# A change to a kernel

A Trainium2 kernel in raw Bass. Each change is traced through the code before it is run; then its result is given, and at the end why.

## The inputs

From the reference program:

~~~python
kernel_name = 'mk_gnn_resnorm_d4_gnn_r64_7ea764'
~~~

The reference program's inputs, by name, type and shape:

~~~text
x: float32 [50000, 96]
src: int32 [25000]
dst: int32 [25000]
edge_attr_17: float32 [25000, 17]
L0_gnn_W1: float32 [96, 17]
L0_gnn_b1: float32 [96]
L0_gnn_W2: float32 [96, 96]
L0_gnn_b2: float32 [96]
L0_gnn_Ws: float32 [96, 96]
L0_gnn_bs: float32 [96]
L0_gnn_Wn: float32 [96, 96]
L0_gnn_bn: float32 [96]
L3_gnn_W1: float32 [96, 96]
L3_gnn_b1: float32 [96]
L3_gnn_W2: float32 [96, 96]
L3_gnn_b2: float32 [96]
L3_gnn_prelu_a: float32 [96]
~~~

## The kernel

This version passes the check below. Parts that the changes do not touch are left out, as marked.

~~~python
from contextlib import ExitStack
import concourse.bass as bass
import numpy as np
from concourse import mybir
fp32 = mybir.dt.float32
bf16 = mybir.dt.bfloat16
i32 = mybir.dt.int32
ALU = mybir.AluOpType
ACT = mybir.ActivationFunctionType
AXX = mybir.AxisListType.X
N, E, D, ED = 50000, 25000, 96, 17
P = 128
U = 4
NT = -(-E // P)
GE = P * U
NGP = NT // U
NI = NGP
GF = E // GE
REST = E - GF * GE
CH = NT // 2
PAD = 65000.0
BIG = 1 << 20
TR = P * NT
LO = 256
HP = 98
NODES = HP * 2 * LO
MAGIC = 12582912.0
MF = 8
F_IN, F_OUT, F_SSTART, F_PD, F_L1 = range(5)
R_KEY, R_COL, R_CE, R_L1, R_CR, R_IC, R_OWN = range(7)
RG = 7
RO = 3
RA, RB, RW, RM = 2, 3, 2, 4
LAG = 12
HALF, FIRST = 25, 2
RECORDS_AT, SUMS_AHEAD = NGP, 3
# ... lines 37 to 42 stand in the diff
LOT_SENT = {"smooth": tuple((p, 0) for p in range(1, 16)) + ((15, 49),) * 2, "conv1": ((0, 49),) * 2}
LOT_LOADED = {"smooth": tuple((p, 42) for p in range(15)) + ((15, 12), (15, 24)), "conv1": ((0, 8), (0, 20))}
AHEAD = 60
EPS = 1e-5
GD = U * D
NP_ = 125
NJ = N // NP_
ZROWS = LO
K1, K2 = 10, 16
BETA = 0.9
THETA = BETA ** K1 + 0.1 * sum(BETA ** i for i in range(K1))
KAP = 1.0 + 0.1 / THETA
ROOTS = {
    "x1": (1.0, EPS),
    "x2": (1.0 + EPS / KAP ** 2, (EPS / KAP) ** 2),
    "x3": (1.0 + EPS * (KAP ** 2 + EPS) / (2 * KAP) ** 2, EPS ** 3 / (2 * KAP) ** 2),
    "twice": (1.0 + EPS / 4, EPS ** 2 / 4),
}
def slots_of(flat):
    return flat.rearrange("(g p u) -> p g u", p=P, u=U)
def by_group(x):
    return x.rearrange("p (g u) -> p g u", u=U)
def rows_of(table, g):
    return table[g * GE:(g + 1) * GE, :].rearrange("(p u) d -> p (u d)", u=U)
class Signal:
    def __init__(self, sem, first):
        self.sem, self.at = sem, first
class Chain:
    def __init__(self, eng, sem):
        self.eng, self.sem, self.n = eng, sem, 0
    def __call__(self, instruction):
        self.n += 1
        instruction.then_inc(self.sem, 1)
        self.eng.wait_ge(self.sem, self.n)
class Tail:
    def __init__(self, prog, s):
        nc = prog.nc
        self.p, self.nc = prog, nc
        nodes, slots = [("nodes", n) for n in range(NJ // U)], [("slots", n) for n in range(NGP)]
        self.jobs = nodes[:AHEAD] + slots + nodes[AHEAD:]
        self.count = len(self.jobs)
        def tmp(n, shape):
            return s.enter_context(nc.sbuf_tensor(f"tail_{n}", shape, fp32))
        self.X = tmp("x", [P, GD])
        self.xt = [tmp(f"xt{k}", [D, GE]) for k in range(2)]
        self.up, self.down = tmp("up", [D, GE]), tmp("down", [D, GE])
        self.Y = [tmp(f"y{k}", [P, GD]) for k in range(2)]
        self.H = tmp("h", [P, GD])
        self.stat, self.mv = tmp("stat", [P, U * 6]), tmp("mv", [P, U * 2])
        self.sc, self.of = ([tmp(f"{n}{k}", [P, U]) for k in range(2)] for n in ("sc", "of"))
        self.mean = tmp("mean", [P, U])
        names = ("landed", "lifted", "rect1", "rect2", "merged1", "merged2", "h1_kept", "h1_stored", "inner", "stats",
                 "rooted", "inverted", "normed")
        (self.landed, self.lifted, self.rect1, self.rect2, self.merged1, self.merged2, self.h1_kept, self.h1_stored,
         self.inner, self.stats, self.rooted, self.inverted, self.normed) = (prog.sem(f"tail_{n}") for n in names)
        self.stored = [prog.sem(f"tail_stored{k}") for k in range(2)]
# ... lines 99 to 151 left out
    def seen(self, eng, n, offset):
# ... lines 153 to 155 left out
        stepped = self.p.shared("pass_stepped")
# ... lines 157 to 161 left out
    def h1_before(self, n):
        return sum(self.slots(k) for k in range(n))
# ... lines 164 to 304 left out
class Program:
    def __init__(self, nc, ctx, ins, out):
        self.nc, self.ctx, self.i, self.out = nc, ctx, ins, out
        self.counters, self.fresh, self.locals = {}, [], []
        self.filled = [self.sem(f"group_filled{r}") for r in range(RG)]
        self.groups = 0
    def sem(self, name):
        return self.ctx.enter_context(self.nc.semaphore(name))
# ... lines 313 to 320 left out
    def shared(self, name, dma=False, pool_dma=False):
        if name not in self.counters:
            self.counters[name] = Signal(self.sem(name), 0 if pool_dma else 16 if dma else 1)
            if not pool_dma:
                self.fresh.append(self.counters[name])
        return self.counters[name]
# ... lines 327 to 330 left out
    def fills(self, q):
        return self.filled[(self.groups + q) % RG]
    def full(self, q):
        return 16 * U * ((self.groups + q) // RG + 1)
    def dram(self, name, shape, dt=fp32):
        return self.nc.dram_tensor(name, shape, dt).ap()
    def build(self):
# ... lines 338 to 395 left out
        self.lot_in, self.lot_out = ([self.sem(f"lot_{n}{k}") for k in range(2)] for n in ("in", "out"))
# ... lines 397 to 521 left out
    def count_edges(self):
# ... lines 523 to 526 left out
        with ExitStack() as s:
# ... lines 528 to 577 left out
            def _(pool):
# ... lines 579 to 601 left out
                for t in range(NT):
# ... lines 603 to 609 left out
                    if t % U == 0 and g >= RG:
                        pool.wait_ge(self.fills(g), self.full(g - RG))
# ... lines 612 to 614 left out
                    ).then_inc(self.fills(g), 16)
# ... lines 616 to 658 left out
            def _(dve):
# ... lines 660 to 719 left out
                def gate(n):
                    dve.wait_ge(G["product"], n + 1)
                    dve.wait_ge(self.fills(n), self.full(n))
# ... lines 723 to 918 left out
    def node_records(self):
        nc = self.nc
        with ExitStack() as s:
            def tmp(name, shape, dt=fp32):
                return s.enter_context(nc.sbuf_tensor(name, shape, dt))
            M = 2 * LO
            deg = [tmp(f"deg{k}", [HP, M]) for k in range(2)]
            cum, end, place, mask = (tmp(n, [HP, M]) for n in ("cum", "end", "place", "mask"))
# ... lines 927 to 950 left out
            def _(dve):
# ... lines 952 to 954 left out
                for k in range(2):
# ... lines 956 to 961 left out
                    link(nc.vector.tensor_scalar(end[:, :], cum[:, :], off[:, 0:1], -1.0, ALU.add, ALU.add))
                    link(nc.vector.tensor_single_scalar(mask[:, :], deg[k][:, :], 0.5, op=ALU.is_gt))
                    if k == 0:
                        link(nc.vector.scalar_tensor_tensor(out=place[:, :], in0=end[:, :], scalar=float(ZROWS),
# ... lines 966 to 968 left out
                    else:
                        link(nc.vector.tensor_mul(record[:, :, F_PD], end[:, :], mask[:, :]))
                    link(nc.vector.tensor_copy(record[:, :, (F_OUT, F_IN)[k]], deg[k][:, :]))
                    if k == 0:
                        link(nc.vector.scalar_tensor_tensor(out=record[:, :, F_SSTART], in0=end[:, :], scalar=1.0,
                                                            in1=deg[k][:, :], op0=ALU.add, op1=ALU.subtract))
                dve.sem_inc(made, 1)
            @block.sync
            def _(sp):
                sp.wait_ge(made, 1)
                sp.dma_start(self.meta.rearrange("(p m) f -> p (m f)", p=HP),
                             record[:, :, :].rearrange("p m f -> p (m f)")).then_inc(stored, 16)
                sp.wait_ge(stored, 16)
    def prepare(self):
        nc, i = self.nc, self.i
        T = self.T
        rows_in = self.XM[:, :].rearrange("p (t c) -> p t c", c=D + MF)
        with ExitStack() as s:
            def tmp(name, shape, dt=fp32):
                return s.enter_context(nc.sbuf_tensor(name, shape, dt))
            ms, md = tmp("meta_s", [P, NT, MF]), rows_in[:, :, D:D + MF]
            halves = slice(0, HALF * U), slice(HALF * U, NT)
            work = [[tmp(f"work{k}{n}", [P, h.stop - h.start])[:, :] for n in range(9)] for k, h in enumerate(halves)]
            record, row = tmp("edge_record", [P, NT, MF]), tmp("record_row", [P, NT], i32)
            blank = tmp("blank_record", [TR + U - E, MF])
            xt = [tmp(f"prep_xt{k}", [D + 2, GE]) for k in range(2)]
            at_ = [tmp(f"prep_at{k}", [D, GE]) for k in range(2)]
            MR = 3
            masks = [tmp(f"prep_mask{k}", [D, GE], bf16) for k in range(MR)]
            stat = tmp("prep_stat", [P, U * 6])
            mv = tmp("prep_mv", [P, U * 2])
            mean = [tmp(f"prep_mean{k}", [P, U]) for k in range(2)]
            sc, of = ([tmp(f"prep_{n}{k}", [P, 2 * U]) for k in range(2)] for n in ("scale", "shift"))
            S = {n: self.local(f"prep_{n}") for n in (
                "blanked", "made", "inner", "const", "roots", "rooted", "scanned", "stepped", "acopied", "aadded",
                "astats", "arooted", "ascaled", "anormed", "astored", "blank_stored", "joined")}
            masked = [self.local(f"prep_masked{k}") for k in range(MR)]
            cont = tmp("cont_s", [P, NT], bf16)
            none = tmp("none_s", [1, 1], bf16)
            seg = tmp("seg_c", [P, NT]), tmp("seg_e", [P, NT])
            got, after = ms, record
            key = got[:, :, R_KEY]
            got_in, linked = self.local("order_landed"), self.local("order_linked")
            def cols(x, g):
                return x[:, g * GD:(g + 1) * GD]
            def own(g):
                return rows_in[:, g * U:(g + 1) * U, 0:D]
            def by_row(x):
                return x.rearrange("p (u d) -> p u d", d=D)
            def scattered(eng):
                for q in range(3 * NGP - RG, 3 * NGP):
                    eng.wait_ge(self.fills(q), self.full(q))
            stage = s.enter_context(ExitStack())
            block = stage.enter_context(nc.Block())
            @block.gpsimd
            def _(pool):
                self.start(pool)
                for k, (index, of, into) in enumerate(((self.src_i, self.meta, ms), (self.dst_i, self.both_t, rows_in))):
                    if k:
# ... lines 1028 to 1035 stand in the diff
                                in_offset=bass.IndirectOffsetOnAxis(ap=index[:, t:t + 1], axis=0),
                            ).then_inc(self.fills(q), 16)
                pool.wait_ge(S["blank_stored"], 16)
                for g in range(NGP):
# ... lines 1040 to 1046 stand in the diff
                            out=self.rec[0:TR, :], out_offset=bass.IndirectOffsetOnAxis(ap=row[:, t:t + 1], axis=0),
                            in_=record[:, t, :], in_offset=None, bounds_check=TR - 1,
                            oob_is_err=False).then_inc(self.fills(q), 16)
                scattered(pool)
            @block.sync
            def _(sp):
                sp.wait_ge(S["blanked"], 1)
                sp.dma_start(self.rec[E:TR + U, :], blank[:, :]).then_inc(S["blank_stored"], 16)
                with nc.allow_non_contiguous_dma(reason="eight numbers of each row"):
                    sp.dma_start(self.both_t[:, D:D + MF], self.meta[0:N, :]).then_inc(S["joined"], 16)
                def load_mask(g):
                    if g >= MR:
                        sp.wait_ge(S["scanned"], g - MR + 1)
                    sp.dma_start(masks[g % MR][:, :], self.mask_d[g * GE:(g + 1) * GE].partition_broadcast(D)
                                 ).then_inc(masked[g % MR], 16)
                def order_in():
                    scattered(sp)
                    for to, k in ((got, 0), (after, 1)):
                        sp.dma_start(to[:, :, :].rearrange("p (g u) f -> p g (u f)", u=U),
                                     self.rec[k:k + TR, :].rearrange("(g p u) f -> p g (u f)", p=P, u=U)).then_inc(got_in, 16)
                def order_out():
                    sp.wait_ge(linked, 1)
                    with nc.allow_non_contiguous_dma(reason="four numbers of each partition"):
                        sp.dma_start(slots_of(self.mask_s[1:TR + 1]), by_group(cont[:, :])).then_inc(self.order_masked, 16)
                with nc.allow_non_contiguous_dma(reason="one number"):
                    sp.dma_start(self.mask_s[0:1].rearrange("(p u) -> p u", p=1), none[:, :]).then_inc(self.order_masked, 16)
                for g in range(NGP + 5):
                    if g < NGP:
                        load_mask(g)
                    if g == RECORDS_AT:
                        order_in()
                    if g == RECORDS_AT + 4:
                        order_out()
                    m = g - 5
                    if 0 <= m < NGP:
                        sp.wait_ge(S["anormed"], m + 1)
                        sp.dma_start(rows_of(self.x1t, m), cols(T, m)).then_inc(S["astored"], 16)
                        sp.dma_start(by_row(rows_of(self.tab2, m)), own(m)).then_inc(S["astored"], 16)
                sp.wait_ge(S["astored"], 32 * NGP)
            @block.tensor
            def _(pe):
                def turn_messages(g):
                    if g >= 2:
                        pe.wait_ge(S["scanned"], g - 1)
                    for u in range(U):
                        last = nc.tensor.transpose(self.bank[g % 2][0:D, u:GE:U], T[:, (g * U + u) * D:(g * U + u + 1) * D],
                                                   self.ident[:, :])
                    return last
                def turn_own(g):
                    q = NGP + g
                    pe.wait_ge(self.fills(q), self.full(q))
                    if g >= 2:
                        pe.wait_ge(S["acopied"], g - 1)
                    for u in range(U):
                        last = nc.tensor.transpose(self.bank[2 + g % 2][0:D, u * P:(u + 1) * P],
                                                   rows_in[:, g * U + u, 0:D], self.ident[:, :])
# ... lines 1103 to 1122 left out
            def _(act):
                a_ = nc.scalar
                def root(n, r, second, spread, done):
# ... lines 1126 to 1129 left out
                    a_.activation(sc[k][0:r, U:2 * U], var, ACT.Sqrt, bias=self.eps[second][0:r, :],
                                  scale=ROOTS[second][0]).then_inc(done, 1)
# ... lines 1132 to 1159 left out
            def _(dve):
# ... lines 1161 to 1186 left out
                def sums(g):
                    dve.wait_ge(S["stepped"], g + 3)
                    x = cols(T, g)
                    link(v.scalar_tensor_tensor(out=by_row(x), in0=by_row(self.bank[4 + g % 2][:, 0:GD]), scalar=0.0,
                                                in1=own(g), op0=ALU.max, op1=ALU.add))
# ... lines 1192 to 1208 left out
                for g in range(NGP + 3):
                    if g in (0, FIRST):
                        part = g // FIRST
                        landed = NGP + (NGP if part else HALF)
                        for q in range(landed - RG, landed):
                            dve.wait_ge(self.fills(q), self.full(q))
# ... lines 1215 to 1233 left out
            done, self.locals = self.locals, []
            @block.gpsimd
            def _(pool):
                for handle in done:
# ... lines 1238 to 1251 left out
        self.locals = done
# ... lines 1253 to 1265 left out
        dve.sem_inc(S["roots"], 1)
        link(v.memset(record[:, h, :], 0.0))
        link(v.tensor_single_scalar(fl, self.src_f[:, h], float(N), op=ALU.is_lt))
        link(v.tensor_add(rank, ms[:, h, F_SSTART], self.cnt[:, h]))
        link(v.scalar_tensor_tensor(out=rank, in0=rank, scalar=float(-BIG), in1=fl, op0=ALU.add, op1=ALU.mult))
        link(v.tensor_scalar(row[:, h], rank, float(BIG), None, ALU.add))
        link(v.tensor_single_scalar(fl, ms[:, h, F_IN], 0.5, op=ALU.is_gt))
        link(v.tensor_scalar(b, ms[:, h, F_L1], float(TR - ZROWS), None, ALU.add))
        link(v.tensor_copy(self.first_i[:, h], b))
        link(v.tensor_tensor(out=a, in0=ms[:, h, F_PD], in1=b, op=ALU.subtract))
        link(v.tensor_mul(a, a, fl))
        link(v.tensor_add(a, a, b))
        link(v.tensor_copy(self.l3[:, h], a))
        for k in range(2):
            link(v.scalar_tensor_tensor(out=b, in0=fl, scalar=float((2 + k) * TR), in1=a, op0=ALU.mult, op1=ALU.add))
            link(v.tensor_copy(self.l2[k][:, h], b))
        link(v.tensor_scalar(b, self.src_f[:, h], float(N - 1), float(TR), ALU.min, ALU.add))
        link(v.tensor_tensor(out=a, in0=ms[:, h, F_PD], in1=b, op=ALU.subtract))
        link(v.tensor_mul(a, a, fl))
        link(v.tensor_tensor(out=record[:, h, R_OWN], in0=a, in1=b, op=ALU.add))
        link(v.tensor_single_scalar(fl, md[:, h, F_OUT], 0.5, op=ALU.is_gt))
        link(v.tensor_scalar(a, md[:, h, F_L1], float(TR - ZROWS), None, ALU.add))
        link(v.tensor_tensor(out=a, in0=a, in1=md[:, h, F_PD], op=ALU.subtract))
        link(v.tensor_mul(a, a, fl))
        link(v.tensor_tensor(out=self.own2[:, h], in0=a, in1=md[:, h, F_PD], op=ALU.add))
        link(v.tensor_copy(record[:, h, R_KEY], self.src_f[:, h]))
        link(v.tensor_copy(record[:, h, R_COL], md[:, h, F_PD]))
        link(v.tensor_copy(record[:, h, R_L1], md[:, h, F_L1]))
        dve.wait_ge(S["rooted"], part + 1)
        link(v.reciprocal(self.dinv_e[:, h], ra))
        link(v.reciprocal(self.dinv_d[:, h], rb))
        link(v.tensor_single_scalar(self.root_d[:, h], rb, 1.0 / 9.0, op=ALU.mult))
        link(v.tensor_tensor(out=self.both[:, h], in0=self.dinv_d[:, h], in1=self.root_d[:, h], op=ALU.add))
        link(v.tensor_copy(record[:, h, R_IC], rc))
        link(v.reciprocal(re, re))
        link(v.tensor_single_scalar(record[:, h, R_CR], re, BETA, op=ALU.mult))
        link(v.reciprocal(rd, rd))
        link(v.tensor_copy(record[:, h, R_CE], rd))
    def passes(self, name, mode):
        nc, i = self.nc, self.i
        K = {"power": K1, "smooth": K2}.get(mode, 1)
        power, smooth, conv = mode == "power", mode == "smooth", mode in ("conv1", "conv2")
        out_rows = mode == "conv2"
        looped = not conv
        tables = {"power": self.tab1, "smooth": self.tab2}.get(mode)
        table_at = 2 * TR if smooth else ZROWS
        first = {"power": self.x1t[:, :], "smooth": self.tab2[0:2 * TR, :], "conv1": self.x3t, "conv2": self.h1t}[mode]
        index0 = {"power": self.col_i, "smooth": self.first_i}.get(mode, self.l3)
        later = self.l1 if power else self.l2
        segments = self.mask_s if power else self.mask_d
        before = {"power": self.col_c, "smooth": self.dinv_e}[mode] if looped else None
        names = ("scaled", "stepped", "scanned", "summed", "made", "ready", "kept", "inner", "stats", "rooted",
                 "inverted", "normed", "copied", "active")
        sig = {n: self.shared(f"pass_{n}") for n in names}
        (scaled, stepped, scanned, summed, made, ready, kept, inner, stats, rooted, inverted, normed, copied,
         active) = (sig[n] for n in names)
# ... lines 1322 to 1328 stand in the diff
        final = K - 1
        steps_of = NGP + (5 if conv else 1)
        late = 1 if conv else 0
        def back_at(g):
            return g + 2 if g + 2 < NGP else g + 1
        def backs(g):
            return [j for j in range(max(0, g - 2), min(g, NGP)) if back_at(j) == g]
        def updated(g):
            return [j for j in range(max(0, g - 3), min(g, NGP)) if back_at(j) + 1 == g]
        def step(eng, p, g):
            eng.wait_ge(stepped.sem, stepped.at + p * steps_of + g + 1)
        def step_back(eng, q):
            step(eng, q // NGP, back_at(q % NGP))
        def group(x, g):
            return x[:, g * GD:(g + 1) * GD]
        def a_bank(q):
            return self.bank[q % RA]
        def b_bank(q):
            return self.bank[RA + q % RB]
        def tile(b, t):
            return b[:, t % U * D:(t % U + 1) * D]
        def stores_before(r, n):
            return len(range(r, n, RO))
        with ExitStack() as s:
            def tmp(n, shape, dt=fp32):
                return s.enter_context(nc.sbuf_tensor(f"{name}_{n}", shape, dt))
            G = [tmp(f"g{r}", [P, GD]) for r in range(RG)]
            O = [tmp(f"o{r}", [P, GD]) for r in range(RO)]
            W = [tmp(f"w{r}", [D, GE]) for r in range(RW)]
            masks = [tmp(f"m{r}", [D, GE], bf16) for r in range(RM)]
# ... lines 1359 to 1365 stand in the diff
                zones, weight = self.sem(f"{name}_ones"), self.v1 if mode == "conv1" else self.v2
            if not conv or out_rows:
                stat, mv = tmp("stat", [P, U * 6]), [tmp(f"mv{k}", [P, U * 2]) for k in range(2)]
                s1, o1, s2, o2 = ([tmp(f"{n}{k}", [P, U]) for k in range(SR)] for n in ("s1", "o1", "s2", "o2"))
            tails = self.tails if looped else None
            lots_before = len(LOT_SENT["smooth"]) if conv else 0
            lots_sent, lots_loaded = LOT_SENT.get(mode, ()), LOT_LOADED.get(mode, ())
            block = s.enter_context(nc.Block())
# ... lines 1374 to 1379 stand in the diff
                if q >= RO:
                    r = q % RO
# ... lines 1382 to 1392 stand in the diff
                return 16 * U * sum(LOTS[k % 2:k:2])
            def send_lots(pool, at):
                for n, when in enumerate(lots_sent):
                    if when == at:
                        send_lot(pool, lots_before + n)
            def send_lot(pool, k):
                a, b = lot_groups(k)
                lot = self.lots[k % 2]
                pool.wait_ge(self.lot_in[k % 2], 16 * (k // 2 + 1))
                for t in range(a * U, b * U):
                    nc.gpsimd.indirect_dma_start(
                        out=self.out, out_offset=bass.IndirectOffsetOnAxis(ap=self.tgt_s[:, t:t + 1], axis=0),
                        in_=lot[:, (t - a * U) * D:(t - a * U + 1) * D], in_offset=None,
                        bounds_check=N - 1, oob_is_err=False).then_inc(self.lot_out[k % 2], 16)
            @block.gpsimd
            def _(pool):
# ... lines 1409 to 1416 stand in the diff
                                in_offset=bass.IndirectOffsetOnAxis(ap=self.own2[:, t:t + 1], axis=0),
                            ).then_inc(self.fills(g), 16)
                for p in range(K):
                    index = later[(p + 1) % 2] if p else index0
# ... lines 1421 to 1430 stand in the diff
                    for g in range(NGP):
                        q = p * NGP + g
                        if q >= RG:
# ... lines 1434 to 1439 stand in the diff
                                in_=tables[0:table_at + (2 - p % 2) * TR, :] if p else first,
                                in_offset=bass.IndirectOffsetOnAxis(ap=index[:, t:t + 1], axis=0),
                            ).then_inc(self.fills(own + q), 16)
                        if out_rows and g >= LAG:
                            send(pool, g - LAG)
                send_lots(pool, (final, NGP))
# ... lines 1446 to 1452 stand in the diff
            def _(pe):
                def turn(q):
                    if before is not None and q < NGP:
                        pe.wait_ge(scaled.sem, scaled.at + q + 1)
                    else:
                        landed(pe, q)
                    if q >= RA and not backs(q % NGP):
                        pe.wait_ge(scanned.sem, scanned.at + q - RA + 1)
                    for u in range(U):
                        last = nc.tensor.transpose(a_bank(q)[0:D, u:GE:U], G[q % RG][:, u * D:(u + 1) * D], self.ident[:, :])
                    return last
                def turn_back(q):
                    pe.wait_ge(scanned.sem, scanned.at + q + 1)
                    if q >= RB:
                        if power:
                            pe.wait_ge(made.sem, made.at + q - RB + 1)
                        else:
                            pe.wait_ge(summed.sem, summed.at + q - RB + 1)
                    for u in range(U):
                        last = nc.tensor.transpose(b_bank(q)[:, u * D:(u + 1) * D], W[q % RW][:, u:GE:U],
                                                   self.ident[0:D, 0:D])
                    return last
                def turn_sums(g):
                    pe.wait_ge(kept.sem, kept.at + g + 1)
                    if g:
                        pe.wait_ge(copied.sem, copied.at + g)
                    for u in range(U):
                        last = nc.tensor.transpose(self.bank[5][0:D, u * P:(u + 1) * P], Z[g % 2][:, u * D:(u + 1) * D],
                                                   self.ident[:, :])
                    return last
                def mult(g):
                    pe.wait_ge(copied.sem, copied.at + g + 1)
                    if g >= 2:
                        pe.wait_ge(active.sem, active.at + g - 1)
                    for u in range(U):
                        last = nc.tensor.matmul(self.bank[6 + g % 2][:, u * D:(u + 1) * D], zt[g % 2][:, u * P:(u + 1) * P],
                                                weight[:, :], start=True, stop=True)
                    return last
                if conv:
                    pe.wait_ge(zones, 2)
                for p in range(K):
                    for g in range(steps_of):
                        for n in backs(g):
                            last = turn_back(p * NGP + n)
                        if looped and g < NGP:
                            background("pe", pe, p, g)
                        if conv and 0 <= g - 4 < NGP:
                            last = turn_sums(g - 4)
                        if conv and 0 <= g - 5 < NGP:
                            last = mult(g - 5)
                        if g < NGP:
                            last = turn(p * NGP + g)
                        last.then_inc(stepped.sem, 1)
            @block.scalar
            def _(act):
                a = nc.scalar
                def prepare(g):
                    landed(act, g)
                    for t in range(g * U, (g + 1) * U):
                        last = a.activation(tile(G[g % RG], t), tile(G[g % RG], t), ACT.Copy, scale=before[:, t:t + 1])
                    last.then_inc(scaled.sem, 1)
                def weigh(g):
# ... lines 1515 to 1517 left out
                    for t in range(g * U, (g + 1) * U):
                        to, of = (tile(Z[g % 2], t),) * 2 if conv else (tile(group(T, g), t), tile(O[q % RO], t))
# ... lines 1520 to 1542 left out
                def normal(g):
                    act.wait_ge(inverted.sem, inverted.at + g + 1)
                    x, y = group(T, g), group(XS, g)
                    for u in range(U):
                        c = slice(u * D, (u + 1) * D)
                        if not out_rows:
# ... lines 1549 to 1553 left out
                for p in range(K):
                    for g in range(NGP + (1 if looped and p < final else 7 + late)):
# ... lines 1556 to 1561 left out
                        if (looped or out_rows) and 0 <= g - 5 - late < NGP:
                            root(g - 5 - late)
                        if (looped or out_rows) and 0 <= g - 7 - late < NGP:
# ... lines 1565 to 1573 left out
            def _(dve):
# ... lines 1575 to 1582 left out
                    dve.wait_ge(masked[q % RM].sem, masked[q % RM].at + 16 * (q // RM + 1))
                    if q % NGP:
                        dve.wait_ge(scanned.sem, scanned.at + q)
                    v.tensor_tensor_scan(out=W[q % RW][:, :], data0=masks[q % RM][:, :], data1=a_bank(q)[0:D, :],
                                         initial=W[(q - 1) % RW][:, GE - 1:GE] if q % NGP else 0.0, op0=ALU.mult,
                                         op1=ALU.add).then_inc(scanned.sem, 1)
                def sum_up(p, g):
                    q = p * NGP + g
                    if back_at(g) == NGP:
                        step_back(dve, q)
                    b = b_bank(q)[:, 0:GD]
                    if conv:
                        if g >= 2:
                            step(dve, 0, g + 2)
                        v.tensor_tensor(out=Z[g % 2][:, :], in0=b, in1=group(XS, g), op=ALU.add).then_inc(summed.sem, 1)
                        return
                    free(dve, q)
                    if p == 0:
                        dve.wait_ge(split, g + 1)
                    if RO <= q:
                        dve.wait_ge(ready.sem, ready.at + min(q - RO + 1, updates))
                    o = O[q % RO][:, :]
                    if p == final:
                        if g >= RO:
                            dve.wait_ge(kept.sem, kept.at + g - RO + 1)
                        link(v.scalar_tensor_tensor(out=o, in0=group(XS, g), scalar=10.0, in1=b, op0=ALU.mult, op1=ALU.add))
                        v.tensor_tensor(out=o, in0=o, in1=group(T, g), op=ALU.add).then_inc(summed.sem, 1)
                        return
                    v.tensor_tensor(out=o, in0=b, in1=group(T, g), op=ALU.add).then_inc(summed.sem, 1)
                def pass_on(p, g):
                    q = p * NGP + g
                    at = slice(g * U, (g + 1) * U)
                    o = O[q % RO][:, :].rearrange("p (u d) -> p u d", d=D)
                    if power:
                        if back_at(g) == NGP:
                            step_back(dve, q)
                        free(dve, q)
                        if q >= RO:
                            dve.wait_ge(ready.sem, ready.at + q - RO + 1)
                        of, by = b_bank(q)[:, 0:GD].rearrange("p (u d) -> p u d", d=D), self.lcoef if p == final else self.coef_s
                    else:
                        dve.wait_ge(summed.sem, summed.at + q + 1)
                        of, by = o, self.coef_d
                    v.tensor_tensor(out=o, in0=of, in1=by[:, at].unsqueeze(2).to_broadcast([P, U, D]), op=ALU.mult
                                    ).then_inc(made.sem, 1)
                def update(p, g):
                    q = p * NGP + g
                    there, o = group(T, g), O[q % RO][:, :]
                    dve.wait_ge(made.sem, made.at + q + 1)
                    if smooth:
                        v.tensor_tensor(out=there, in0=o, in1=group(XS, g), op=ALU.add).then_inc(ready.sem, 1)
                    elif p == 0:
                        v.tensor_copy(there, o).then_inc(ready.sem, 1)
                    else:
                        dve.wait_ge(ready.sem, ready.at + q - NGP + 1)
                        if p != final - 1:
# ... lines 1639 to 1645 stand in the diff
                        link(v.tensor_tensor(out=cube, in0=cube, in1=by, op=ALU.mult))
                        link(v.scalar_tensor_tensor(out=there, in0=group(XS, g), scalar=KAP, in1=there, op0=ALU.mult,
                                                    op1=ALU.add))
                        dve.sem_inc(ready.sem, 1)
                def spread(g):
                    x, mvg = group(T, g), mv[g % 2]
                    if g:
                        dve.wait_ge(stats.sem, stats.at + g)
                    if g >= 2:
                        dve.wait_ge(rooted.sem, rooted.at + g - 1)
                        dve.wait_ge(inverted.sem, inverted.at + g - 1)
                    for u in range(U):
                        last = v.bn_stats(out=stat[:, u * 6:(u + 1) * 6], in_=x[:, u * D:(u + 1) * D])
                    link(last)
                    for u in range(U):
                        last = v.bn_aggr(out=mvg[:, u * 2:(u + 1) * 2], in_=stat[:, u * 6:(u + 1) * 6])
                    last.then_inc(stats.sem, 1)
                def invert(g):
                    dve.wait_ge(rooted.sem, rooted.at + g + 1)
                    dve.wait_ge(stats.sem, stats.at + g + 1)
                    if g >= SR:
                        dve.wait_ge(normed.sem, normed.at + g - SR + 1)
                    k = g % SR
                    sc, of, sd, od = (x_[k][:, :] for x_ in (s1, o1, s2, o2))
                    mu = mv[g % 2][:, :].rearrange("p (u c) -> p u c", c=2)[:, :, 0]
                    def shift(to, by):
                        return v.scalar_tensor_tensor(out=to, in0=mu, scalar=-1.0, in1=by, op0=ALU.mult, op1=ALU.mult)
                    if power:
                        v.reciprocal(sd, sd)
                    link(v.reciprocal(sc, sc))
                    if smooth:
                        link(v.tensor_tensor(out=sd, in0=sc, in1=self.dinv_d[:, g * U:(g + 1) * U], op=ALU.mult))
                    last = shift(of, sc)
                    if not out_rows:
                        last = shift(od, sd)
                    last.then_inc(inverted.sem, 1)
                def activate(g):
                    step(dve, 0, g + 5)
                    if g >= 2 and not out_rows:
                        dve.wait_ge(normed.sem, normed.at + g - 1)
                    h = H[g % 2][:, :]
                    z = self.bank[6 + g % 2][:, 0:GD]
                    link(v.scalar_tensor_tensor(
                        out=h.rearrange("p (u d) -> p u d", d=D), in0=z.rearrange("p (u d) -> p u d", d=D),
                        scalar=0.0, in1=self.slope[:, :].unsqueeze(1).to_broadcast([P, U, D]), op0=ALU.min,
                        op1=ALU.mult))
                    link(v.scalar_tensor_tensor(out=h, in0=z, scalar=0.0, in1=h, op0=ALU.max, op1=ALU.add))
                    dve.sem_inc(active.sem, 1)
                    if out_rows:
                        x = group(T, g)
                        link(v.tensor_tensor(out=x, in0=x, in1=h, op=ALU.add))
                if conv:
                    for x in zt:
                        v.memset(x[D:D + 1, :], 1.0).then_inc(zones, 1)
                if smooth:
                    for g in range(NGP):
                        dve.wait_ge(self.fills(g), self.full(g))
# ... lines 1703 to 1708 left out
                for p in range(K):
# ... lines 1710 to 1723 left out
                    for g in range(NGP + 7 + late):
# ... lines 1725 to 1733 left out
                        if (looped or out_rows) and 0 <= g - 6 - late < NGP:
# ... lines 1735 to 1738 left out
                        if (looped or out_rows) and 0 <= g - 4 - late < NGP:
# ... lines 1740 to 1746 left out
            def _(sp):
# ... lines 1748 to 1754 left out
                def load_lot(k):
                    a, b = lot_groups(k)
                    if k >= 2:
                        sp.wait_ge(self.lot_out[k % 2], lots_out(k))
# ... lines 1759 to 1772 left out
                for p in range(K):
                    at = table_at + p % 2 * TR
                    for g in range(NGP + (1 if p < final else 8 + late)):
# ... lines 1776 to 1781 left out
                        if p < final:
                            for n in backs(g):
                                q = p * NGP + n
                                sp.wait_ge(made.sem, made.at + q + 1)
                                sp.dma_start(rows_of(tables[at:at + TR, :], n), O[q % RO][:, :]
                                             ).then_inc(stored[q % RO].sem, 16)
# ... lines 1788 to 1793 left out
                for r in range(RO):
                    if looped:
                        sp.wait_ge(stored[r].sem, stored[r].at + 16 * stores_before(r, updates))
        self.groups += own + K * NGP
# ... lines 1798 to 1805 left out
        for x in (stats, rooted, inverted):
            x.at += NGP * (looped or out_rows)
# ... lines 1808 to 1810 left out
        for r in range(RO):
# ... lines 1812 to 1839 left out
~~~

## The check

Each version is built for the chip and then run in the instruction-level simulator with its race detector on. The run must end, and the outputs must be finite and agree with the reference within bounds. A version can fail by a data race, a semaphore race, a deadlock, NaN or inf, wrong values, a read of memory that it has not written, or a refusal by the build. The simulator fills memory that was never written with NaN and refuses most reads of bytes that still belong to an earlier tile. The race detector takes semaphore waits and drains, with what follows from them, as order. Queue order serves between TensorE's matmuls and transposes, except in the row-tile case below; on another engine it does not order a compute instruction's write after an earlier compute instruction's read, whatever the distance. It also counts as data races, when nothing orders them, two engines on one PSUM bank and 32-partition quadrant, reads included; two matmuls from different row tiles of one tiling mode into one bank and quadrant; and two Pool instructions in which different Q7 cores both read or both write the same 16 partitions, the cores being counted from each operand's start partition. A wait on an engine's compute instruction covers its earlier compute instructions. Most reads of SBUF or PSUM bytes last written under another tensor's name are refused, padding included.

## Change 1, to the kernel above

~~~diff
--- before.py
+++ after.py
@@ -37,6 +37,7 @@
 PERIOD = 6
 SLOTS = 40
 OWN = 25
+AHEAD_GROUPS = 2
 SR = 3
 LOT_ROOM = (4, 3)
 LOTS = (2,) * 10 + (3,) * 5 + (3, 4, 3, 4)
@@ -1028,8 +1029,8 @@
                         pool.wait_ge(S["joined"], 16)
                     for g in range(NGP):
                         q = k * NGP + g
-                        if q >= RG:
-                            pool.wait_ge(self.fills(q), self.full(q - RG))
+                        if q >= AHEAD_GROUPS:
+                            pool.wait_ge(self.fills(q - AHEAD_GROUPS), self.full(q - AHEAD_GROUPS))
                         for t in range(g * U, (g + 1) * U):
                             nc.gpsimd.indirect_dma_start(
                                 out=into[:, t, :], out_offset=None, in_=of,
@@ -1040,7 +1041,7 @@
                     q = 2 * NGP + g
                     if g in (0, HALF):
                         pool.wait_ge(S["made"], 1 + g // HALF)
-                    pool.wait_ge(self.fills(q), self.full(q - RG))
+                    pool.wait_ge(self.fills(q - AHEAD_GROUPS), self.full(q - AHEAD_GROUPS))
                     pool.wait_ge(S["stepped"], min(g + SUMS_AHEAD, NGP))
                     for t in range(g * U, (g + 1) * U):
                         nc.gpsimd.indirect_dma_start(
@@ -1322,7 +1323,7 @@
         stored = [self.shared(f"pass_stored{r}", True) for r in range(RO)]
         masked = [self.shared(f"pass_masked{r}", True) for r in range(RM)]
         ended = self.shared("pass_ended", True)
-        sent = self.shared("pass_sent", pool_dma=True)
+        sent = [self.sem(f"rows_sent{r}") for r in range(RO)] if out_rows else []
         T, XS = self.T, self.XS
         updates = (K - 1) * NGP
         own = NGP * smooth
@@ -1359,7 +1360,7 @@
             if smooth:
                 split = self.sem("own_split")
             if power:
-                own_landed = self.sem("own_landed")
+                own_landed = [self.sem(f"own_landed{r}") for r in range(RO)]
             if conv:
                 Z, zt, H = ([tmp(f"{n}{k}", sh) for k in range(2)] for n, sh in (("z", [P, GD]), ("zt", [D + 1, GE]),
                                                                                ("h", [P, GD])))
@@ -1374,6 +1375,10 @@
             def background(kind, eng, p, g):
                 if tails and 1 <= g <= SLOTS and p < final:
                     tails.turn(kind, eng, (p + (K1 - 1) * smooth) * SLOTS + g - 1)
+            def own_chunk(t):
+                return t // OWN * -(-OWN // U) + t % OWN // U
+            def own_count(k, end):
+                return 16 * sum(own_chunk(t) < end and own_chunk(t) % RO == k % RO for t in range(NT))
             def landed(eng, q):
                 eng.wait_ge(self.fills(own + q), self.full(own + q))
             def free(eng, q):
@@ -1382,11 +1387,14 @@
                     eng.wait_ge(stored[r].sem, stored[r].at + 16 * stores_before(r, min(q, updates)))
             def send(pool, g):
                 pool.wait_ge(normed.sem, normed.at + g + 1)
+                back = 1 if g < NGP - LAG else AHEAD_GROUPS
+                if g >= back:
+                    pool.wait_ge(sent[(g - back) % RO], 16 * U * len(range((g - back) % RO, g - back + 1, RO)))
                 for t in range(g * U, (g + 1) * U):
                     nc.gpsimd.indirect_dma_start(
                         out=self.out, out_offset=bass.IndirectOffsetOnAxis(ap=self.tgt_d[:, t:t + 1], axis=0),
                         in_=T[:, t * D:(t + 1) * D], in_offset=None, bounds_check=N - 1, oob_is_err=False,
-                    ).then_inc(sent.sem, 16)
+                    ).then_inc(sent[g % RO], 16)
             def lot_groups(k):
                 return sum(LOTS[:k]), sum(LOTS[:k + 1])
             def lots_out(k):
@@ -1409,8 +1417,8 @@
                 self.start(pool)
                 if smooth:
                     for g in range(NGP):
-                        if g >= RG:
-                            pool.wait_ge(self.fills(g), self.full(g - RG))
+                        if g >= AHEAD_GROUPS:
+                            pool.wait_ge(self.fills(g - AHEAD_GROUPS), self.full(g - AHEAD_GROUPS))
                         for t in range(g * U, (g + 1) * U):
                             nc.gpsimd.indirect_dma_start(
                                 out=T[:, t * D:(t + 1) * D], out_offset=None, in_=first,
@@ -1421,10 +1429,14 @@
                     if p:
                         if power:
                             for t in range((p - 1) * OWN, min(p * OWN, NT)):
+                                n = own_chunk(t)
+                                if n >= AHEAD_GROUPS and own_chunk(t - 1) != n:
+                                    k = n - AHEAD_GROUPS
+                                    pool.wait_ge(own_landed[k % RO], own_count(k, k + 1))
                                 nc.gpsimd.indirect_dma_start(
                                     out=XS[:, t * D:(t + 1) * D], out_offset=None, in_=self.x1t,
                                     in_offset=bass.IndirectOffsetOnAxis(ap=self.own1[:, t:t + 1], axis=0),
-                                ).then_inc(own_landed, 16)
+                                ).then_inc(own_landed[own_chunk(t) % RO], 16)
                         send_lots(pool, (p, 0))
                         for r in range(RO):
                             pool.wait_ge(stored[r].sem, stored[r].at + 16 * stores_before(r, p * NGP))
@@ -1434,6 +1446,9 @@
                             step(pool, (q - RG) // NGP, (q - RG) % NGP)
                         elif smooth:
                             pool.wait_ge(self.fills(own + q), self.full(own + q - RG))
+                        back = 1 if out_rows and g > LAG else AHEAD_GROUPS
+                        if q >= back:
+                            pool.wait_ge(self.fills(own + q - back), self.full(own + q - back))
                         for t in range(g * U, (g + 1) * U):
                             nc.gpsimd.indirect_dma_start(
                                 out=tile(G[q % RG], t), out_offset=None,
@@ -1446,7 +1461,8 @@
                 if out_rows:
                     for g in range(NGP - LAG, NGP):
                         send(pool, g)
-                    pool.wait_ge(sent.sem, sent.at + 16 * NT)
+                    for r in range(RO):
+                        pool.wait_ge(sent[r], 16 * U * len(range(r, NGP, RO)))
                     for k in range(2):
                         pool.wait_ge(self.lot_out[k], 16 * U * sum(LOTS[k::2]))
             @block.tensor
@@ -1639,7 +1655,8 @@
                             v.tensor_tensor(out=there, in0=there, in1=o, op=ALU.add).then_inc(ready.sem, 1)
                             return
                         if g == 0:
-                            dve.wait_ge(own_landed, 16 * NT)
+                            for r in range(RO):
+                                dve.wait_ge(own_landed[r], own_count(r, own_chunk(NT - 1) + 1))
                         by = self.icoef[:, g * U:(g + 1) * U].unsqueeze(2).to_broadcast([P, U, D])
                         cube = there.rearrange("p (u d) -> p u d", d=D)
                         link(v.tensor_tensor(out=there, in0=there, in1=o, op=ALU.add))
~~~

### Trace

1. Hunks in order.
 - Constants: AHEAD_GROUPS = 2.
 - `prepare` gathers: the wait at `q >= RG` becomes a wait on group q-2, over the seven `filled` semaphores.
 - `prepare` scatter to `self.rec`: the same replacement.
 - `sent`: one shared Signal becomes three semaphores `rows_sent0..2`, conv2 only.
 - `own_landed`: one semaphore becomes three.
 - Helpers `own_chunk` and `own_count`.
 - `send`: a new wait on an earlier group; increments go to `sent[g % RO]`.
 - Smooth's own-row gathers into T: wait on group g-2.
 - Power's XS loads: a wait per chunk, increments spread over three semaphores.
 - Main gather loop: an added wait on group q-2 or q-1.
 - End of conv2: three waits for one.
 - DVE `update`: three waits for one.

2. Constants by hand. NT = ceil(25000/128) = 196, U = 4, NGP = 49, GE = 512, RG = 7, RO = 3, LAG = 12, K1 = 10, K2 = 16. A group is four indirect DMAs of +16, so 64; `full(q)` is 64*((groups+q)//7 + 1), the total on that semaphore once group q has landed.

3. `prepare` gathers. Trips q = 0 and 1 issue with no wait. Trip 2 executes `pool.wait_ge(self.fills(0), self.full(0))`; trip 7 waits for group 5; trip 97 waits for group 95. Question: does dropping the wait for q-7 let two groups increment one semaphore at once? Group 7 shares its semaphore with group 0. Group 0 was waited for by the Pool at trip 2, before trip 7 was issued. In general q-7 was waited for at trip q-5. So one group at most is in flight per semaphore, and no partial mixture of two groups can meet the value. The Trainium skill warns precisely of two DMAs in flight sharing a semaphore; here the four DMAs of one group share it, but the wait is for all 64, which only all four can supply.

4. Can that wait hang? The awaited group was issued earlier on the same Pool queue, and a DMA already issued needs nothing further from the Pool's program. At k = 1 the count continues with q = 49, waiting for 47, which was issued in k = 0. No cycle arises.

5. Scatter. q = 98 waits for 96 (an `rows_in` gather), q = 99 for 97, q = 100 for 98, q = 146 for 144. The old wait named `self.fills(q), self.full(q - RG)`; group 91 is covered by trip 93's wait in the gather loop. The last seven are still covered by `scattered(pool)`, which loops from 140 to 146. The `made` and `stepped` waits remain, so reads of `record` and `row` keep their order. The index of `fills(q - AHEAD_GROUPS)` is never negative in either loop.

6. `sent`. The name `out_rows` is bound above the new line, so the conditional list builds. It is empty for the other modes; `send` is called only under `if out_rows`, as is the final wait. Could the semaphore name be made twice? conv2 is the only mode with `out_rows`, and `self.sem` is entered in the program's context under three distinct names. The former Signal began at 0 (`0 if pool_dma`), so a plain semaphore from 0 matches. Whether the omitted tail of `passes` uses `sent.at` is not shown; nothing printed does.

7. `send` counts. g = 0: no wait. g = 1: back = 1, waits `sent[0]` for 64*len(range(0,1,3)) = 64. g = 4: waits `sent[0]` for 64*len(range(0,4,3)) = 128, groups 0 and 3. g = 36: waits for 35, `sent[2]` at 64*12 = 768. g = 37 = NGP-LAG: back = 2, again group 35, already met. g = 38 waits for 36, g = 48 for 46. Reuse: group 39 shares with 36, waited for at 38; group 38 shares with 35, waited for at 36. So each semaphore has one group in flight. Final waits: r = 0 has 17 groups, 1088; r = 1 and 2 have 16, 1024. 17+16+16 = 49, so all are reachable.

8. Chunk numbering. `-(-OWN // U)` = 7. Tiles 0..24 give chunks 0..6, the seventh holding tile 24 alone. Tile 25 gives 7. Tile 195 gives 7*7 + 20//4 = 54. Numbers 0..54 all occur, in issue order. Pass 8 covers tiles 175..195; pass 9's range(200,196) is empty.

9. Chunk waits. At tile 8, n = 2 and the previous tile's chunk is 1, so it waits `own_landed[0]` for own_count(0,1) = 64. At tile 25, n = 7: it waits for chunk 5, `own_landed[2]`, with chunks 2 and 5, eight tiles, 128. At tile 28, n = 8: it waits for chunk 6, on semaphore 0, chunks 0, 3, 6: 4+4+1 tiles, 144. The short chunk is counted by tiles, so the value is attainable. Tile 195, n = 54, waits for 52. Does chunk n overlap n-3 on its semaphore? n-3 was waited for when n-1 began. No overlap.

10. DVE side. `own_count(r, own_chunk(NT - 1) + 1)` has end 55, so each r counts every tile of its residue; the three sum to 16*196. These waits stand at p = final-1 = 8, g = 0, after the Pool's pass-8 issue in its own program, with that issue ahead of pass 8's gathers. The first read of XS in that branch follows all three waits, which together cover what the old single one did.

11. Smooth's own gathers. g = 2 waits for 0, and g = 7 relies on group 0 having been waited for at g = 2. At the main loop q = 0 and 1 have no new wait, but the retained `elif smooth` line waits on own+q-7, groups 42 and 43, so the semaphores are still singly occupied.

12. Main gathers. The `step(pool, ...)` wait that frees G[q % RG] stays. The new wait comes after it and names a group issued earlier: in conv2, g = 12 waits for 10 and g = 13 for 12. Later passes take q-2 across the boundary, q = 49 waiting for 47. Could the added stall close a ring with PE or DVE? It depends on DMA completion alone, so it only delays.

13. Resources. Net new semaphores are four (sent +2, own +2) against the 256 on the core, of which some are reserved; the full total is not printed. No tile or operand shape changed. The DMAs keep their access patterns, issuing engine and bounds arguments.

14. Weighing. Every removed wait for the group seven back is implied by an earlier wait on the same queue, every threshold is reachable, and each ring semaphore carries one group or chunk at a time. The riskiest new access is the XS read behind the split `own_landed`; `for r in range(RO): dve.wait_ge(own_landed[r], ...)` closes it. The remaining doubt lies in omitted lines that might still name `sent`. The forecast is a pass.

Verdict before the run: it passes the check (chance of passing: 88 in 100).

### Result

The version passed the check. It also gave the right result on a Trainium2 chip.

## Why change 1 passed

A near version failed with a semaphore race:

~~~text
SemaphoreRace: Pool (I-21737) waits for semaphore $237 own_landed >= 16, which can be met by Pool (I-21713) (incremented it to 16) and also by Pool (I-21734) (incremented it to 128): on hardware the wait may pass after either.
~~~

From that version to this one (the hunks that bear on the fault; 3 others are left out):

~~~diff
--- before.py
+++ after.py
@@ -1361,5 +1361,5 @@
                 split = self.sem("own_split")
             if power:
-                own_landed = self.sem("own_landed")
+                own_landed = [self.sem(f"own_landed{r}") for r in range(RO)]
             if conv:
                 Z, zt, H = ([tmp(f"{n}{k}", sh) for k in range(2)] for n, sh in (("z", [P, GD]), ("zt", [D + 1, GE]),
@@ -1376,4 +1376,8 @@
                 if tails and 1 <= g <= SLOTS and p < final:
                     tails.turn(kind, eng, (p + (K1 - 1) * smooth) * SLOTS + g - 1)
+            def own_chunk(t):
+                return t // OWN * -(-OWN // U) + t % OWN // U
+            def own_count(k, end):
+                return 16 * sum(own_chunk(t) < end and own_chunk(t) % RO == k % RO for t in range(NT))
             def landed(eng, q):
                 eng.wait_ge(self.fills(own + q), self.full(own + q))
@@ -1405,7 +1409,4 @@
                 pool.wait_ge(self.lot_in[k % 2], 16 * (k // 2 + 1))
                 for t in range(a * U, b * U):
-                    done = t - a * U - AHEAD_GROUPS * U + 1
-                    if done > 0:
-                        pool.wait_ge(self.lot_out[k % 2], lots_out(k) + 16 * done)
                     nc.gpsimd.indirect_dma_start(
                         out=self.out, out_offset=bass.IndirectOffsetOnAxis(ap=self.tgt_s[:, t:t + 1], axis=0),
@@ -1429,10 +1430,12 @@
                         if power:
                             for t in range((p - 1) * OWN, min(p * OWN, NT)):
-                                if t >= AHEAD_GROUPS * U:
-                                    pool.wait_ge(own_landed, 16 * (t - AHEAD_GROUPS * U + 1))
+                                n = own_chunk(t)
+                                if n >= AHEAD_GROUPS and own_chunk(t - 1) != n:
+                                    k = n - AHEAD_GROUPS
+                                    pool.wait_ge(own_landed[k % RO], own_count(k, k + 1))
                                 nc.gpsimd.indirect_dma_start(
                                     out=XS[:, t * D:(t + 1) * D], out_offset=None, in_=self.x1t,
                                     in_offset=bass.IndirectOffsetOnAxis(ap=self.own1[:, t:t + 1], axis=0),
-                                ).then_inc(own_landed, 16)
+                                ).then_inc(own_landed[own_chunk(t) % RO], 16)
                         send_lots(pool, (p, 0))
                         for r in range(RO):
@@ -1459,5 +1462,6 @@
                     for g in range(NGP - LAG, NGP):
                         send(pool, g)
-                    pool.wait_ge(sent.sem, sent.at + 16 * NT)
+                    for r in range(RO):
+                        pool.wait_ge(sent[r], 16 * U * len(range(r, NGP, RO)))
                     for k in range(2):
                         pool.wait_ge(self.lot_out[k], 16 * U * sum(LOTS[k::2]))
~~~

The easiest place to break was the set of waits in mid-stream on semaphores that Pool DMAs raise. The near version kept one `own_landed` and waited `16 * (t - AHEAD_GROUPS * U + 1)` before tile t, with up to eight loads, tile t-8's and the seven after it, in flight on the same semaphore. At t = 8 that is `own_landed >= 16`, the wait in the message. The message says that the increment to 16 and another one to 128 (16*8, likely the eighth load) can both meet it, so the wait does not show that tile 0 landed. The Trainium skill states the same rule for DMAs in flight on one semaphore.

This version gives chunk n the semaphore `own_landed[own_chunk(t) % RO]` and, before chunk n, waits for chunk n-2's full total with `pool.wait_ge(own_landed[k % RO], own_count(k, k + 1))`. Chunk n-5, the one before it on that semaphore, was awaited when chunk n-3 began, so only chunk n-2 can still add to the semaphore at that wait, and the value needs all of its DMAs.

`sent[g % RO]` separates the output groups likewise, and `fills` uses seven semaphores. The per-tile wait on `lot_out` inside `send_lot`, of the same pattern, is gone.

The trace in hindsight. Steps 3, 7 and 9 decided it: they show that one group or chunk at most is in flight per semaphore, the condition that the near version's `own_landed` broke. Recounted and right: 64 per group; 768 at g = 36; final 1088, 1024, 1024; chunk numbers 0 to 54; 128 at tile 25; 144 for chunk 8; four more semaphores net.

One detail of step 9 is false: tile 28 is the last of chunk 7 (`28 % 25 // 4` is 0), so chunk 8 and its wait for 144 begin at tile 29; the argument does not change. Step 6 left open whether omitted lines still name `sent.at`, and step 13 the semaphore total; the pass settles both for this build.

To carry over. When waits are added in mid-stream on a semaphore that DMAs raise, check that everything still in flight on it at the wait is needed to reach the value, or raises it only after the increments that the wait counts; a ring of semaphores does this if each slot's earlier group was awaited before the slot is reused and each wait is for the full total of the group in flight.
